# A change to a kernel

A Trainium2 kernel in raw Bass. Each change is traced through the code before it is run; then its result is given, and at the end why.

## The inputs

From the reference program:

~~~python
kernel_name = 'mk_dlrm_tower_d1_rec_r8_0800b3'
~~~

The reference program's inputs, by name, type and shape:

~~~text
r_dense_t: float32 [512, 256]
ids: int32 [512, 26]
tbl_0: float32 [1250, 64]
tbl_1: float32 [12500, 64]
tbl_2: float32 [12500, 64]
tbl_3: float32 [1250, 64]
tbl_4: float32 [1000, 64]
tbl_5: float32 [1000, 64]
tbl_6: float32 [12500, 64]
tbl_7: float32 [1250, 64]
tbl_8: float32 [1250, 64]
tbl_9: float32 [1250, 64]
tbl_10: float32 [1000, 64]
tbl_11: float32 [12500, 64]
tbl_12: float32 [1000, 64]
tbl_13: float32 [1000, 64]
tbl_14: float32 [1000, 64]
tbl_15: float32 [125000, 64]
tbl_16: float32 [1250, 64]
tbl_17: float32 [125000, 64]
tbl_18: float32 [1250, 64]
tbl_19: float32 [125000, 64]
tbl_20: float32 [12500, 64]
tbl_21: float32 [12500, 64]
tbl_22: float32 [1000, 64]
tbl_23: float32 [1000, 64]
tbl_24: float32 [12500, 64]
tbl_25: float32 [1000, 64]
W_top1: float32 [768, 512]
b_top1: float32 [512]
W_top2: float32 [512, 256]
b_top2: float32 [256]
W_top3: float32 [256, 1]
L0_rec_Wd: float32 [128, 256]
L0_rec_gd: float32 [128]
L0_rec_bd: float32 [128]
L0_rec_Ws: float32 [128, 64]
L0_rec_gs: float32 [128]
L0_rec_bs: float32 [128]
L0_rec_Wsi: float32 [32, 26]
L0_rec_gsi: float32 [32]
L0_rec_bsi: float32 [32]
L0_rec_Wl: float32 [512, 528]
L0_rec_gl: float32 [512]
L0_rec_bl: float32 [512]
~~~

## The kernel

This version passes the check below. Parts that the changes do not touch are left out, as marked.

~~~python
import numpy as np
import concourse.bass as bass
from concourse import mybir
from contextlib import ExitStack
BATCH = 512
N_SP = 26
D_SP = 64
E = 128
PROJ = 32
D_DENSE = 256
MAXD = 512
DIMS = 384
# ... lines 13 to 19 stand in the diff
CHUNKS = 4
EX = HALF // CHUNKS
SLOTS = 2 * EX // 4
COLS = EX * PROJ
LAST_OF = [((EX * (m + 1)) * N_SP - 1) // P for m in range(CHUNKS)]
PAIRS = [list(range(0 if m == 0 else LAST_OF[m - 1] + 1, LAST_OF[m] + 1)) for m in range(CHUNKS)]
NEEDS = [list(range(EX * m * N_SP // P, LAST_OF[m] + 1)) for m in range(CHUNKS)]
FIRST_EX = [P * g // N_SP for g in range(GROUPS)]
SPAN = max((P * g + P - 1) // N_SP - FIRST_EX[g] + 1 for g in range(GROUPS))
PAIR_CHUNKS = PROJ // 2 * PROJ // P
EXTRA = 2 + 2 * PROJ
GRAM = 2 + PROJ
DUP = PROJ // 2
ZB = 2 + (GRAM + DUP) * PROJ
def feature_pairs():
    k = 1 + np.arange(PAIR_CHUNKS)[:, None, None] * 4 + np.arange(4)[None, :, None]
    first = np.broadcast_to(np.arange(PROJ)[None, None, :], (PAIR_CHUNKS, 4, PROJ))
    return first.reshape(PAIR_CHUNKS, P), ((first + k) % PROJ).reshape(PAIR_CHUNKS, P), \
        np.broadcast_to(k, first.shape).reshape(PAIR_CHUNKS, P)
def example_order():
    order = np.zeros(P, np.int64)
    for b in range(P):
# ... lines 42 to 48 stand in the diff
    ctx = ExitStack()
    with ctx:
        def sb(name, shape, dt=F32):
            return ctx.enter_context(nc.sbuf_tensor(name, shape, dt))
        def bank(name, cols=512):
            return ctx.enter_context(nc.psum_tensor(name, [P, cols], F32))
        def sem(name):
            return ctx.enter_context(nc.semaphore(name))
# ... lines 57 to 78 stand in the diff
        bl = part(B, b_at, 3)
        b1 = part(B, b_at, HT)
        b2 = part(B, b_at, H2 // P)
        w3 = part(B, b_at, H2 // P)
        gb = part(B, b_at, 4 * PAIR_CHUNKS).rearrange("p (w c) -> p w c", w=4)
        gb_x = part(B, b_at, 2)[0:PROJ, :]
        hot = part(B, b_at, 3 * PAIR_CHUNKS * EXTRA).rearrange("p (w c n) -> p w c n", w=3, c=PAIR_CHUNKS)
        hot_x = part(B, b_at, 2 * EXTRA)[0:PROJ, :].rearrange("p (w n) -> p w n", w=2)
        ones = sb("ones", [P, P])
        quad = sb("quad", [P, P])
        wsc = sb("wsc", [P, P])
        ws_g = sb("ws_g", [D_SP + 1, E])
        proj = sb("proj", [P, GROUPS, SPAN, PROJ])
        wsi_c = sb("wsi_c", [N_SP, PROJ])
# ... lines 93 to 104 left out
        w2 = sb("w2", [P, HT, H2])
        bias1 = sb("bias1", [P, HT])
        bias_row = sb("bias_row", [1, H1])
        dn = sb("dn", [P, 2, BATCH])
        wd = sb("wd", [P, 2, E])
# ... lines 110 to 112 left out
        h1_dense = sb("h1_dense", [P, HT, BATCH])
        rows_t = sb("rows_t", [P, 4, P])
        prod = sb("prod", [P, 4, 2, D_SP])
# ... lines 116 to 118 left out
        mix = sb("mix", [D_SP + 1, 2, EX, PROJ])
# ... lines 120 to 122 left out
        y_inv = sb("y_inv", [P, 2 * EX])
        tok = sb("tok", [P, 2, 2 * EX, GRAM])
        grams = sb("grams", [P, GRAM, CHUNKS * SLOTS])
        zb = sb("zb", [P, ZB])
        zp = sb("zp", [P, PAIR_CHUNKS * P])
        zt = sb("zt", [P, PAIR_CHUNKS + 1, P])
        zc = sb("zc", [P, 4, P])
        z_sq = sb("z_sq", [P, 4, P])
        z_sum = sb("z_sum", [P, P])
        z_std = sb("z_std", [P, P])
        z_inv = sb("z_inv", [P, P])
        h1_pre = sb("h1_pre", [P, HT, P])
        h1 = sb("h1", [P, HT, P])
        h2 = sb("h2", [P, H2 // P, P])
        y_sb = sb("y_sb", [1, BATCH])
        p_rt = bank("p_rt")
        p_q = bank("p_q")
        p_mix = bank("p_mix")
        p_y = bank("p_y", 1024)
        p_g = bank("p_g")
        p_a = bank("p_a")
# ... lines 144 to 151 stand in the diff
            "bias_done")
        wsi_ready, wsc_ready, quad_ready, wd_ready, proj_ready, bs_ready, select_ready, x_ready = sems(
            "wsi_ready", "wsc_ready", "quad_ready", "wd_ready", "proj_ready", "bs_ready", "select_ready", "x_ready")
        dense_done, dense_out, pair_means, extra_mean, pairs_ready, wf_ready, bias_ready, top_ready = sems(
            "dense_done", "dense_out", "pair_means", "extra_mean", "pairs_ready", "wf_ready", "bias_ready", "top_ready")
        bias_out, bias_turned, share_ready = sems("bias_out", "bias_turned", "share_ready")
        gathered = sems(*[f"gathered{m}" for m in range(CHUNKS)])
        rt_done, rt_out, q_done, prod_done, q_red, q_rooted, q_inverted, rows_scaled, mix_done, mix_out = sems(
            "rt_done", "rt_out", "q_done", "prod_done", "q_red", "q_rooted", "q_inverted", "rows_scaled",
            "mix_done", "mix_out")
        y_done, y_squared, y_red, y_rooted, y_inverted, tok_made, x_put, gram_done, gram_out = sems(
            "y_done", "y_squared", "y_red", "y_rooted", "y_inverted", "tok_made", "x_put", "gram_done", "gram_out")
        z_turned, zb_made, zt_done, zt_out, zc_done, zc_out, z_squared, z_summed, zvar_done, z_rooted = sems(
            "z_turned", "zb_made", "zt_done", "zt_out", "zc_done", "zc_out", "z_squared", "z_summed", "zvar_done",
            "z_rooted")
        z_inverted, h1_done, h1_scaled, h1_summed, h1_out, h2_done, h2_out, out_done, out_put, stored = sems(
            "z_inverted", "h1_done", "h1_scaled", "h1_summed", "h1_out", "h2_done", "h2_out", "out_done", "out_put",
            "stored")
        block = ctx.enter_context(nc.Block())
        def back(t, m, k):
            return (t, m - k) if k <= m else (t - 1, m - k + CHUNKS)
        def real(t, m=0):
            return not isinstance(t, int) or 0 <= t < TILES
        def n(t, m=0):
            return CHUNKS * t + m + 1
        def free_after(eng, sem, count):
            if not isinstance(count, int) or count > 0:
                eng.wait_ge(sem, count)
        def banks(t):
            last = isinstance(t, int) and t == TILES - 1
            return (p_mix, p_rt) if last else (p_a, p_b)
        def chunk_cols(g, m):
            lo = max(FIRST_EX[g], EX * m)
            hi = min((P * g + P - 1) // N_SP, EX * m + EX - 1) + 1
            return (lo - EX * m) * PROJ, (hi - EX * m) * PROJ, lo - FIRST_EX[g], hi - FIRST_EX[g]
# ... lines 187 to 195 stand in the diff
            sp.dma_start(wx[:, :], w_dense_token).then_inc(wp_in, 16)
            sp.wait_ge(gathered[0], 32 * len(PAIRS[0]))
            for k in range(3):
                sp.dma_start(w1[:, k, :], w_top1[:, k, :]).then_inc(w1_in, 16)
            for k in range(HT // 2):
                sp.dma_start(w2[:, 2 * k:2 * k + 2, :], w_top2[:, 2 * k:2 * k + 2, :]).then_inc(w2_in, 16)
            sp.wait_ge(out_put, TILES)
            sp.dma_start(out, y_sb[:, :]).then_inc(stored, 16)
            sp.wait_ge(stored, 16)
        @block.gpsimd
        def _(pool):
            pool.wait_ge(ids_in, 16)
            pool.tensor_tensor(idx[:, :, :], ids_sb[:, 0:TILES, :],
                               ids_sb[:, TILES:TILES + 1, :].broadcast_to([P, TILES, 2 * GROUPS]), ALU.add)\
                .then_inc(idx_made, 1)
            pool.wait_ge(idx_made, 1)
            for t in range(TILES):
                for m in range(CHUNKS):
                    if t:
                        pool.wait_ge(mix_done, n(t - 1, min(m + 1, CHUNKS - 1)))
                    for g in PAIRS[m]:
                        for half in range(2):
                            c = half * GROUPS + g
                            pool.indirect_dma_start(
                                out=rows[:, g, half, :], out_offset=None, in_=table,
                                in_offset=bass.IndirectOffsetOnAxis(ap=idx[:, t, c:c + 1], axis=0))\
                                .then_inc(gathered[m], 16)
        @block.tensor
        def _(pe):
# ... lines 225 to 243 stand in the diff
                at = {0: p_y[:, 0:BATCH], 1: p_y[:, BATCH:2 * BATCH], 2: p_g[:, :], 3: p_b[:, :]}[h]
                pe.wait_ge(w1_d_in, 16)
                if h == 3:
                    pe.wait_ge(x_rooted, 1)
                for k in range(2):
                    mm = pe.matmul(at, w1_d[:, k, h * P:(h + 1) * P], dn[:, k, :], start=(k == 0), stop=(k == 1))
                mm.then_inc(dense_done, 1)
            def extra_weights(chunks):
                pe.wait_ge(select_ready, 1)
                pe.wait_ge(bias_ready, 1)
                pe.wait_ge(wp_in, 32)
                for c in chunks:
                    pe.matmul(p_b[0:EXTRA, :], m_sel[:, c, :], wp[:, c, :], start=(c == 0), stop=False)
                if PAIR_CHUNKS - 1 in chunks:
                    pe.matmul(p_b[0:EXTRA, :], m_x[:, :], wx[:, :], start=False, stop=True).then_inc(extra_done, 1)
            def top_bias():
                pe.wait_ge(dense_out, HT)
                pe.wait_ge(b_in, 16)
                pe.wait_ge(w1_in, 48)
                for k in range(3):
                    mm = pe.matmul(p_b[0:1, :], bl[:, k:k + 1], w1[:, k, :], start=(k == 0), stop=(k == 2))
                mm.then_inc(bias_done, 1)
            def turn_bias():
                pe.wait_ge(bias_out, 1)
                for h in range(HT):
                    mm = pe.matmul(p_b[:, h * P:(h + 1) * P], bias_row[:, h * P:(h + 1) * P], ones[0:1, :],
                                   start=True, stop=True)
                mm.then_inc(bias_turned, 1)
            def transpose_rows(t, m):
                pe.wait_ge(gathered[m], 32 * len(PAIRS[m]) * (t + 1))
                for i, g in enumerate(PAIRS[m]):
                    mm = pe.transpose(p_rt[:, i * P:(i + 1) * P],
                                      rows[:, g, :, :].rearrange("p h d -> p (h d)"), ident)
                mm.then_inc(rt_done, 1)
            def quad_rows(t, m):
                pe.wait_ge(rt_out, n(t, m))
                for i in range(len(PAIRS[m])):
                    mm = pe.matmul(p_q[:, i * P:(i + 1) * P], rows_t[:, i, :], quad[:, :], start=True, stop=True)
                mm.then_inc(q_done, 1)
            def mix_tables(t, m):
                pe.wait_ge(rows_scaled, n(t, m))
                for i, g in enumerate(NEEDS[m]):
                    lo, hi, j0, j1 = chunk_cols(g, m)
                    mm = pe.matmul(p_mix[:, lo:hi], rows[:, g, :, :].rearrange("p h d -> p (h d)"),
                                   proj[:, g, j0:j1, :], start=(i == 0), stop=(i == len(NEEDS[m]) - 1),
                                   skip_group_check=True)
                mm.then_inc(mix_done, 1)
            def widen(t, m):
                for half in range(2):
                    pe.wait_ge(mix_out, 2 * n(t, m) - 1 + half)
                    free_after(pe, tok_made, 2 * n(t, m) - 3 + half)
                    pe.matmul(p_y[:, half * COLS:(half + 1) * COLS], ws_g[:, :],
                              mix[:, half, :, :].rearrange("p b q -> p (b q)"), start=True, stop=True)\
                        .then_inc(y_done, 1)
            def token_products(t, m):
                pe.wait_ge(tok_made, 2 * n(t, m))
                pe.wait_ge(x_put, n(t, m))
                free_after(pe, gram_out, n(t, m) - 1)
                for b in range(2 * EX):
                    j, s = b % 4, (EX // 4) * (b // EX) + b % EX // 4
                    mm = pe.matmul(p_g[32 * j:32 * j + 32, s * GRAM:(s + 1) * GRAM], tok[:, m % 2, b, 2:GRAM],
                                   tok[:, m % 2, b, :], start=True, stop=True)
                mm.then_inc(gram_done, 1)
            def turn_features(t):
                to, to_b = banks(t)
                pe.wait_ge(zb_made, t + 1)
                if to is p_a:
                    free_after(pe, out_put, t)
                pe.transpose(to_b[0:EXTRA, 0:P], zb[:, 0:EXTRA], ident)
                pe.matmul(to_b[0:1, 0:P], ones[:, 0:1], xt[:, bass.ds(t * P, P)], start=True, stop=True)
# ... lines 314 to 341 stand in the diff
                for o in range(H2 // P):
                    for k in range(HT):
                        mm = pe.matmul(to_b[:, o * P:(o + 1) * P], w2[:, k, o * P:(o + 1) * P], h1[:, k, :],
                                       start=(k == 0), stop=(k == HT - 1))
                mm.then_inc(h2_done, 1)
            def top3(t):
                to, _ = banks(t)
                pe.wait_ge(h2_out, t + 1)
                for k in range(H2 // P):
                    mm = pe.matmul(to[0:1, 0:P], w3[:, k:k + 1], h2[:, k, :], start=(k == 0), stop=(k == 1))
                mm.then_inc(out_done, 1)
            def step(t, m):
                before, third = back(t, m, 1), back(t, m, 3)
                if real(t):
                    transpose_rows(t, m)
                if m == 0 and isinstance(t, int) and t == 0:
                    dense_share(2)
                if m == 1 and real(t - 2):
                    feature_variance(t - 2)
                if real(*before):
                    mix_tables(*before)
                if m == 0 and real(t - 2):
                    interact(t - 2)
                if m == 2 and real(t - 2):
                    top2(t - 2)
                if real(t):
                    quad_rows(t, m)
                if m == 3 and real(t - 1):
                    turn_features(t - 1)
                if real(*third):
                    token_products(*third)
                if m == 1 and real(t - 2):
                    top1(t - 2)
                if m == 2 and real(t - 2):
                    top3(t - 2)
# ... lines 377 to 382 stand in the diff
            dense_share(1)
            step(0, 0)
            dense_share(3)
            pe.wait_ge(dense_out, 2)
            step(0, 1)
            top_bias()
            pe.wait_ge(proj_ready, 2)
            step(0, 2)
            turn_bias()
            extra_weights([0, 1])
            step(0, 3)
            extra_weights([2, 3])
            step(1, 0)
            step(1, 1)
            step(1, 2)
            pe.wait_ge(x_ready, TILES)
            pe.wait_ge(wf_ready, 1)
            step(1, 3)
            pe.wait_ge(pairs_ready, PAIR_CHUNKS)
            pe.wait_ge(top_ready, 3)
            pe.wait_ge(w2_in, 32)
            with pe.Fori(2, TILES) as t:
# ... lines 405 to 429 stand in the diff
            act.wait_ge(x_var, 1)
            act.activation(x_std[:, :], p_b[:, :], ACT.Sqrt, bias=eps).then_inc(x_rooted, 1)
            def rows_out(t, m):
                act.wait_ge(rt_done, n(t, m))
                w = len(PAIRS[m]) * P
                act.activation(rows_t[:, 0:len(PAIRS[m]), :], p_rt[:, 0:w], ACT.Copy).then_inc(rt_out, 1)
            def mix_move(t, m):
                act.wait_ge(mix_done, n(t, m))
                for half in range(2):
                    act.activation(mix[0:D_SP, half, :, :].rearrange("p b q -> p (b q)"),
                                   p_mix[half * D_SP:(half + 1) * D_SP, :], ACT.Copy).then_inc(mix_out, 1)
            def row_root(t, m):
                act.wait_ge(q_red, n(t, m))
                k = len(PAIRS[m])
                act.activation(q_std[:, 0:k, :], q_var[:, 0:k, :], ACT.Sqrt, bias=eps).then_inc(q_rooted, 1)
            def gram_move(t, m):
                if m == 0:
                    free_after(act, zb_made, t)
                act.wait_ge(gram_done, n(t, m))
                act.activation(grams[:, :, m * SLOTS:(m + 1) * SLOTS].rearrange("p c s -> p s c"),
                               p_g[:, 0:SLOTS * GRAM].rearrange("p (s c) -> p s c", c=GRAM),
                               ACT.Copy).then_inc(gram_out, 1)
# ... lines 452 to 462 left out
            def token_root(t, m):
                act.wait_ge(y_red, 2 * n(t, m))
                act.activation(y_std[:, :], y_var[:, :], ACT.Sqrt, bias=eps).then_inc(y_rooted, 1)
            def dense_move(h):
                act.wait_ge(dense_done, h + 1)
                at = {0: p_y[:, 0:BATCH], 1: p_y[:, BATCH:2 * BATCH], 2: p_g[:, :], 3: p_b[:, :]}[h]
                act.activation(h1_dense[:, h, :], at, ACT.Copy).then_inc(dense_out, 1)
            def centre_extra():
                act.wait_ge(extra_mean, 1)
                act.activation(wf[:, :], p_b[0:EXTRA, :], ACT.Identity, bias=less_mean_x).then_inc(wf_ready, 1)
            def scale_pairs(c):
                act.wait_ge(pair_means, 1)
                act.wait_ge(extra_done, 1)
                act.activation(wp[:, c, :], wp[:, c, :], ACT.Identity, bias=less_mean[:, c:c + 1],
                               scale=aa[:, c:c + 1]).then_inc(pairs_ready, 1)
            def bias_move():
                act.wait_ge(bias_done, 1)
                act.activation(bias_row[:, :], p_b[0:1, :], ACT.Copy).then_inc(bias_out, 1)
            def add_bias(h):
                act.wait_ge(bias_ready, 1)
                act.activation(h1_dense[:, h, :], h1_dense[:, h, :], ACT.Identity, bias=bias1[:, h:h + 1])\
                    .then_inc(share_ready, 1)
            def scale_top(k):
                act.wait_ge(bias_done, 1)
                act.activation(w1[:, k, :], w1[:, k, :], ACT.Copy, scale=gl[:, k:k + 1]).then_inc(top_ready, 1)
            def features_out(t):
                to, to_b = banks(t)
                act.wait_ge(zt_done, t + 1)
                act.activation(zt[:, 0:PAIR_CHUNKS, :], to[:, :], ACT.Copy)
                act.activation(zt[0:EXTRA, PAIR_CHUNKS, :], to_b[0:EXTRA, 0:P], ACT.Copy).then_inc(zt_out, 1)
            def interactions_out(t):
                to, _ = banks(t)
                act.wait_ge(zc_done, t + 1)
                act.activation(zc[:, :, :], to[:, :], ACT.Copy).then_inc(zc_out, 1)
                act.wait_ge(zc_out, t + 1)
                act.activation(z_sq[:, :, :], zc[:, :, :], ACT.Square, scale=float(MAXD) ** -0.5).then_inc(z_squared, 1)
            def feature_root(t):
                _, to_b = banks(t)
                act.wait_ge(zvar_done, t + 1)
                act.activation(z_std[:, :], to_b[:, 0:P], ACT.Sqrt, bias=eps).then_inc(z_rooted, 1)
            def relu1(t):
                act.wait_ge(h1_summed, t + 1)
                act.activation(h1[:, :, :], h1_pre[:, :, :], ACT.Relu).then_inc(h1_out, 1)
            def relu2(t):
                _, to_b = banks(t)
                act.wait_ge(h2_done, t + 1)
                for o in range(H2 // P):
                    i = act.activation(h2[:, o, :], to_b[:, o * P:(o + 1) * P], ACT.Relu, bias=b2[:, o:o + 1])
                i.then_inc(h2_out, 1)
            def outputs(t):
# ... lines 513 to 519 stand in the diff
                if m == 0 and isinstance(t, int) and t == 0:
                    dense_move(2)
                if m == 1 and real(t - 2):
                    feature_root(t - 2)
                if real(*second):
                    token_root(*second)
                if real(*before):
                    mix_move(*before)
                if m == 0 and real(t - 2):
                    interactions_out(t - 2)
                if m == 2 and real(t - 2):
# ... lines 531 to 536 stand in the diff
                    gram_move(*third)
                if m == 2 and real(t - 2):
                    outputs(t - 2)
                if between:
                    between()
                if real(*before):
                    put_dense_token(*before)
                    square(*before)
                if m == 1 and real(t - 2):
                    relu1(t - 2)
            dense_move(0)
            dense_move(1)
# ... lines 549 to 560 stand in the diff
            t, u = TILES - 1, TILES - 2
            token_root(t, 2)
            mix_move(t, 3)
            gram_move(t, 1)
            put_dense_token(t, 3)
# ... lines 566 to 579 stand in the diff
            outputs(t)
        @block.vector
        def _(dve):
# ... lines 583 to 586 left out
                dve.wait_ge(dve_step, steps[0])
            dve.memset(ones[:, :], 1.0).then_inc(ones_made, 1)
# ... lines 589 to 608 stand in the diff
                                   ALU.subtract))
            def make_proj(g0, g1):
                wide = [P, g1 - g0, SPAN, PROJ]
                dve.tensor_tensor(proj[:, g0:g1, :, :], wsi_rows[:, g0:g1, :].unsqueeze(2).broadcast_to(wide),
                                  own[:, g0:g1, :].unsqueeze(3).broadcast_to(wide), ALU.mult).then_inc(proj_ready, 1)
            make_proj(0, LAST_OF[0] + 1)
            dve.wait_ge(ws_ws, 1)
            dve.tensor_tensor(quad[:, :], p_mix[:, 0:P], same_half, ALU.mult).then_inc(quad_ready, 1)
            dve.tensor_copy(ws_g[D_SP:D_SP + 1, :], bs_row)
            dve.wait_ge(col_sums, 1)
            for half in range(2):
                i = dve.tensor_copy(mix[D_SP:D_SP + 1, half, :, :],
                                    p_q[D_SP:D_SP + 1, 0:PROJ].unsqueeze(1).broadcast_to([1, EX, PROJ]))
            i.then_inc(bs_ready, 1)
            def dense_token(t):
                at = slice(t * P, (t + 1) * P)
                dve.wait_ge(x_rooted, 1)
                done(dve.reciprocal(xt[:, at], x_std[:, at]))
                done(dve.tensor_tensor(xt[:, at], xt[:, at], p_a[:, at], ALU.mult))
                dve.tensor_scalar(xt[:, at], xt[:, at], gd, bd, ALU.mult, ALU.add).then_inc(x_ready, 1)
            def selectors():
                dve.wait_ge(b_in, 16)
# ... lines 631 to 640 left out
                dve.scalar_tensor_tensor(out=m_x[:, :], in0=hot_x[:, 1, :], scalar=gb_x[:, 1:2], in1=m_x[:, :],
                                         op0=ALU.mult, op1=ALU.add).then_inc(select_ready, 1)
            def pair_sums(chunks):
                dve.wait_ge(wp_in, 32)
                for c in chunks:
                    i = dve.tensor_reduce(row_sum[:, c:c + 1], wp[:, c, :], AX.X, ALU.add)
                if PAIR_CHUNKS - 1 in chunks:
                    done(i)
                    dve.scalar_tensor_tensor(out=less_mean, in0=row_sum, scalar=-1.0 / MAXD, in1=aa, op0=ALU.mult,
                                             op1=ALU.mult).then_inc(pair_means, 1)
            def extra_sums():
                dve.wait_ge(extra_done, 1)
                done(dve.tensor_reduce(row_sum_x, p_b[0:EXTRA, :], AX.X, ALU.add))
                dve.tensor_scalar(less_mean_x, row_sum_x, -1.0 / MAXD, None, ALU.mult).then_inc(extra_mean, 1)
# ... lines 655 to 658 left out
            def scale_rows(t, m):
# ... lines 660 to 662 left out
                dve.tensor_tensor(prod[:, 0:k, :, :], p_q[:, 0:k * P].rearrange("p (g h d) -> p g h d", h=2, d=D_SP),
                                  here, ALU.mult).then_inc(prod_done, 1)
# ... lines 665 to 669 left out
                dve.tensor_tensor(here, here, q_inv[:, 0:k, :].unsqueeze(3).broadcast_to([P, k, 2, D_SP]),
                                  ALU.mult).then_inc(rows_scaled, 1)
# ... lines 672 to 677 left out
            def make_tokens(t, m):
# ... lines 679 to 682 left out
                for half in range(2):
                    b = slice(half * EX, (half + 1) * EX)
                    dve.tensor_tensor(tok[:, m % 2, b, 2:GRAM],
                                      p_y[:, half * COLS:(half + 1) * COLS].rearrange("p (b q) -> p b q", q=PROJ),
                                      y_inv[:, b].unsqueeze(2).broadcast_to([P, EX, PROJ]), ALU.mult)\
                        .then_inc(tok_made, 1)
            def features(t):
                dve.wait_ge(gram_out, n(t, CHUNKS - 1))
                free_after(dve, zt_done, t)
                dve.transpose(zb[:, 2:2 + GRAM * PROJ], grams[:, :, :].rearrange("p c s -> p (c s)"))\
                    .then_inc(z_turned, 1)
                dve.wait_ge(z_turned, 2 * t + 1)
                at = 2 + GRAM * PROJ
                dve.tensor_copy(zb[:, at:at + DUP * PROJ], zb[:, 2 + 2 * PROJ:2 + (2 + DUP) * PROJ])\
                    .then_inc(z_turned, 1)
                dve.wait_ge(z_turned, 2 * t + 2)
                base = zb[:, EXTRA + PROJ:EXTRA + PROJ + 1]
                diagonals = bass.AP(base.tensor, base.offset, [base.ap[0], [PROJ, PROJ // 2], [PROJ + 1, PROJ]])
                dve.tensor_copy(zp[:, :].rearrange("p (k q) -> p k q", q=PROJ), diagonals).then_inc(zb_made, 1)
            def sum_squares(t):
                dve.wait_ge(z_squared, t + 1)
                dve.tensor_reduce(z_sum[:, :], z_sq[:, :, :].rearrange("p o b -> p b o"), AX.X, ALU.add)\
                    .then_inc(z_summed, 1)
            def invert_deviation(t):
                dve.wait_ge(z_rooted, t + 1)
                dve.reciprocal(z_inv[:, :], z_std[:, :]).then_inc(z_inverted, 1)
            def first_layer(t):
                to, _ = banks(t)
                dve.wait_ge(z_inverted, t + 1)
                dve.wait_ge(h1_done, t + 1)
                free_after(dve, h1_out, t)
                dve.tensor_tensor(h1_pre[:, :, :], to[:, :].rearrange("p (h b) -> p h b", h=HT),
                                  z_inv[:, :].unsqueeze(1).broadcast_to([P, HT, P]), ALU.mult).then_inc(h1_scaled, 1)
# ... lines 716 to 718 left out
            def step(t, m, between=None):
                before, second = (back(t, m, k) for k in (1, 2))
                if real(*second):
                    make_tokens(*second)
                if m == 1 and real(t - 2):
                    invert_deviation(t - 2)
                if real(t):
                    scale_rows(t, m)
                if m == 0 and real(t - 2):
                    sum_squares(t - 2)
                if m == 1 and real(t - 2):
                    first_layer(t - 2)
                if m == 2 and real(t - 1):
                    features(t - 1)
                if between:
                    between()
                if real(*before):
# ... lines 736 to 752 stand in the diff
                    step(t, m)
            t, u = TILES - 1, TILES - 2
# ... lines 755 to 765 stand in the diff
    import concourse.bacc as bacc
    from concourse.bass_utils import run_bass_kernel_spmd
    x = {k: np.asarray(v) for k, v in inputs.items()}
    tables = [x[f"tbl_{k}"] for k in range(N_SP)]
    table = np.concatenate(tables, axis=0)
    starts = np.cumsum([0] + [t.shape[0] for t in tables[:-1]]).astype(np.int32)
    def cols(*parts):
        out = []
        for p in parts:
            p = np.asarray(p, np.float32).reshape(p.shape[0], -1)
            out.append(np.concatenate([p, np.zeros((P - p.shape[0], p.shape[1]), np.float32)]))
        return np.ascontiguousarray(np.concatenate(out, axis=1))
    def halves(v, k):
        return v.reshape(k, P).T
    flat = np.arange(GROUPS * P).reshape(GROUPS, P)
    of_table, of_example = flat % N_SP, flat // N_SP
    offsets = np.tile(starts[of_table].T, (1, 2))
    ids = x["ids"].reshape(TILES, 2 * GROUPS, P).transpose(2, 0, 1)
    ids = np.ascontiguousarray(np.concatenate([ids, offsets[:, None, :]], axis=1)).astype(np.int32)
    wsi, ws = x["L0_rec_Wsi"], x["L0_rec_Ws"]
# ... lines 786 to 795 stand in the diff
    wl_t = x["L0_rec_Wl"].T
    w_pairs = wl_t[i * (i - 1) // 2 + j]
    w_pairs[twice] = 0
    w_pairs = np.ascontiguousarray(w_pairs.transpose(1, 0, 2))
    tok = np.arange(PROJ) + 1
    w_dense_token = np.ascontiguousarray(wl_t[tok * (tok - 1) // 2])
    gsi, bsi = x["L0_rec_gsi"], x["L0_rec_bsi"]
    gb = np.stack([gsi[first], gsi[second], bsi[first], bsi[second]]).transpose(2, 0, 1)
    hot = np.zeros((P, 3, PAIR_CHUNKS, EXTRA), np.float32)
    for c in range(PAIR_CHUNKS):
        hot[np.arange(P), 0, c, 2 + PROJ + first[c]] = 1
        hot[np.arange(P), 1, c, 2 + PROJ + second[c]] = 1
        hot[:, 2, c, 1] = E
    hot_x = np.zeros((PROJ, 2, EXTRA), np.float32)
    hot_x[np.arange(PROJ), 0, 2 + np.arange(PROJ)] = 1
    hot_x[:, 1, 0] = 1
    setup_b = cols(x["L0_rec_gd"][:, None], x["L0_rec_bd"][:, None], halves(x["L0_rec_gl"][:DIMS], 3),
                   halves(x["L0_rec_bl"][:DIMS], 3), halves(x["b_top1"], H1 // P), halves(x["b_top2"], H2 // P),
                   halves(x["W_top3"][:, 0], H2 // P), gb, np.stack([gsi, bsi], axis=1), hot, hot_x)
    w1 = x["W_top1"]
    w1, w1_dense = (w.reshape(-1, P, H1).transpose(1, 0, 2) for w in (w1[:DIMS], w1[MAXD:]))
    w2 = x["W_top2"].reshape(H1 // P, P, H2).transpose(1, 0, 2)
# ... lines 818 to 824 stand in the diff
    args = [nc.dram_tensor(k, v.shape, mybir.dt.from_np(v.dtype), kind="ExternalInput").ap()
            for k, v in arrays.items()]
    out = nc.dram_tensor("out_y", (1, BATCH), mybir.dt.float32, kind="ExternalOutput").ap()
    dlrm_tower(nc, *args, out)
    r = run_bass_kernel_spmd(nc, [arrays], core_ids=[0])
    y = r.results[0]["out_y"].reshape(TILES, P)
    got = np.zeros((TILES, P), np.float32)
    got[:, order] = y
    return got.reshape(BATCH, 1)
~~~

## The check

Each version is built for the chip and then run in the instruction-level simulator with its race detector on. The run must end, and the outputs must be finite and agree with the reference within bounds. A version can fail by a data race, a semaphore race, a deadlock, NaN or inf, wrong values, a read of memory that it has not written, or a refusal by the build. The simulator fills memory that was never written with NaN and refuses most reads of bytes that still belong to an earlier tile.

## Change 1, to the kernel above

~~~diff
--- before.py
+++ after.py
@@ -13,7 +13,7 @@
 H1, H2 = 512, 256
 EPS = 1e-5
 P = 128
-WAKE = 10
+WAKE = 8
 TILES = BATCH // P
 HALF = P // 2
 GROUPS = HALF * N_SP // P
@@ -42,7 +42,7 @@
         half, m, i = b // HALF, b % HALF // EX, b % EX
         order[32 * (i % 4) + SLOTS * m + (EX // 4) * half + i // 4] = b
     return order
-def dlrm_tower(nc, table, ids, setup_a, setup_b, w_pairs, w_dense_token, w_top1, w_top1_dense, w_top2, dense, w_dense, out):
+def dlrm_tower(nc, table, ids, first, setup_a, setup_b, w_pairs, w_dense_token, w_top1, w_top1_dense, w_top2, dense, w_dense, out):
     F32, I32 = mybir.dt.float32, mybir.dt.int32
     ALU, ACT, AX = mybir.AluOpType, mybir.ActivationFunctionType, mybir.AxisListType
     HT = H1 // P
@@ -57,22 +57,23 @@
         ids_sb = sb("ids_sb", [P, TILES + 1, 2 * GROUPS], I32)
         idx = sb("idx", [P, TILES, 2 * GROUPS], I32)
         rows = sb("rows", [P, GROUPS, 2, D_SP])
+        F = sb("first_sb", [P, first.shape[1]])
         A = sb("setup_a_sb", [P, setup_a.shape[1]])
         B = sb("setup_b_sb", [P, setup_b.shape[1]])
-        a_at, b_at = [0], [0]
+        f_at, a_at, b_at = [0], [0], [0]
         def part(of, at, n):
             at[0] += n
             return of[:, at[0] - n:at[0]]
+        centre = part(F, f_at, P)
+        ws2 = part(F, f_at, P)
+        wsi_t = part(F, f_at, PROJ)[0:N_SP, :]
+        eps = part(F, f_at, 1)
         ident = part(A, a_at, P)
-        centre = part(A, a_at, P)
         same_half = part(A, a_at, P)
-        ws2 = part(A, a_at, P)
         gs_row = part(A, a_at, E)
         wsi_rows = part(A, a_at, GROUPS * PROJ).rearrange("p (g q) -> p g q", g=GROUPS)
         own = part(A, a_at, GROUPS * SPAN).rearrange("p (g j) -> p g j", g=GROUPS)
-        wsi_t = part(A, a_at, PROJ)[0:N_SP, :]
         bs_row = part(A, a_at, E)[D_SP:D_SP + 1, :]
-        eps = part(A, a_at, 1)
         gd = part(B, b_at, 1)
         bd = part(B, b_at, 1)
         gl = part(B, b_at, 3)
@@ -144,8 +145,8 @@
         p_b = bank("p_b")
         def sems(*names):
             return [ctx.enter_context(nc.semaphore(name)) for name in names]
-        ids_in, a_in, b_in, wp_in, w1_in, w1_d_in, w2_in, dn_in = sems(
-            "ids_in", "a_in", "b_in", "wp_in", "w1_in", "w1_d_in", "w2_in", "dn_in")
+        ids_in, first_in, a_in, b_in, wp_in, w1_in, w1_d_in, w2_in, wd_in, dn_in = sems(
+            "ids_in", "first_in", "a_in", "b_in", "wp_in", "w1_in", "w1_d_in", "w2_in", "wd_in", "dn_in")
         ones_made, tok_ones_made, dve_step, idx_made = sems("ones_made", "tok_ones_made", "dve_step", "idx_made")
         ws_centred, col_sums, ws_ws, x_proj, x_var, x_squared, x_rooted, extra_done, bias_done = sems(
             "ws_centred", "col_sums", "ws_ws", "x_proj", "x_var", "x_squared", "x_rooted", "extra_done",
@@ -187,9 +188,10 @@
         @block.sync
         def _(sp):
             sp.dma_start(ids_sb[:, :, :], ids).then_inc(ids_in, 16)
+            sp.dma_start(F[:, :], first).then_inc(first_in, 16)
+            sp.dma_start(wd[:, :, :], w_dense).then_inc(wd_in, 16)
+            sp.dma_start(dn[:, :, :], dense).then_inc(dn_in, 16)
             sp.dma_start(A[:, :], setup_a).then_inc(a_in, 16)
-            sp.dma_start(wd[:, :, :], w_dense).then_inc(dn_in, 16)
-            sp.dma_start(dn[:, :, :], dense).then_inc(dn_in, 16)
             sp.dma_start(w1_d[:, :, :], w_top1_dense).then_inc(w1_d_in, 16)
             sp.dma_start(B[:, :], setup_b).then_inc(b_in, 16)
             sp.dma_start(wp[:, :, :], w_pairs).then_inc(wp_in, 16)
@@ -225,19 +227,19 @@
             pe.wait_ge(ones_made, 1)
             for _ in range(WAKE):
                 pe.matmul(p_b[:, 0:P], ones[:, :], ones[:, :], start=True, stop=True)
-            pe.wait_ge(a_in, 16)
+            pe.wait_ge(first_in, 16)
             pe.matmul(p_rt[:, 0:P], centre, ws2, start=True, stop=True)
             pe.matmul(p_rt[:, P:2 * P], ws2, centre, start=True, stop=True).then_inc(ws_centred, 1)
             pe.wait_ge(wsi_ready, 1)
             pe.matmul(p_q[D_SP:D_SP + 1, 0:PROJ], ones[0:N_SP, 0:1], wsi_c[:, :], start=True, stop=True)\
                 .then_inc(col_sums, 1)
-            pe.wait_ge(wsc_ready, 1)
-            pe.matmul(p_mix[:, 0:P], wsc[:, :], wsc[:, :], start=True, stop=True).then_inc(ws_ws, 1)
             pe.wait_ge(wd_ready, 1)
-            pe.wait_ge(dn_in, 32)
+            pe.wait_ge(dn_in, 16)
             for k in range(2):
                 mm = pe.matmul(p_a[:, :], wd[:, k, :], dn[:, k, :], start=(k == 0), stop=(k == 1))
             mm.then_inc(x_proj, 1)
+            pe.wait_ge(wsc_ready, 1)
+            pe.matmul(p_mix[:, 0:P], wsc[:, :], wsc[:, :], start=True, stop=True).then_inc(ws_ws, 1)
             pe.wait_ge(x_squared, 1)
             pe.matmul(p_b[:, :], ones[:, :], x_sq[:, :], start=True, stop=True).then_inc(x_var, 1)
             def dense_share(h):
@@ -314,28 +316,30 @@
                 for c in range(PAIR_CHUNKS):
                     mm = pe.transpose(to[:, c * P:(c + 1) * P], zp[:, c * P:(c + 1) * P], ident)
                 mm.then_inc(zt_done, 1)
-            def interact(t):
+            def interact(t, blocks=range(4)):
                 to, _ = banks(t)
                 pe.wait_ge(zt_out, t + 1)
-                for o in range(4):
+                for o in blocks:
                     for c in range(PAIR_CHUNKS):
                         pe.matmul(to[:, o * P:(o + 1) * P], wp[:, c, o * P:(o + 1) * P], zt[:, c, :],
                                   start=(c == 0), stop=False)
                     mm = pe.matmul(to[:, o * P:(o + 1) * P], wf[:, o * P:(o + 1) * P],
                                    zt[0:EXTRA, PAIR_CHUNKS, :], start=False, stop=True)
-                mm.then_inc(zc_done, 1)
+                if 3 in blocks:
+                    mm.then_inc(zc_done, 1)
             def feature_variance(t):
                 _, to_b = banks(t)
                 pe.wait_ge(z_summed, t + 1)
                 pe.matmul(to_b[:, 0:P], ones[:, :], z_sum[:, :], start=True, stop=True).then_inc(zvar_done, 1)
-            def top1(t):
+            def top1(t, blocks=range(HT)):
                 to, _ = banks(t)
                 pe.wait_ge(zc_out, t + 1)
-                for h in range(HT):
+                for h in blocks:
                     for k in range(3):
                         mm = pe.matmul(to[:, h * P:(h + 1) * P], w1[:, k, h * P:(h + 1) * P], zc[:, k, :],
                                        start=(k == 0), stop=(k == 2))
-                mm.then_inc(h1_done, 1)
+                if HT - 1 in blocks:
+                    mm.then_inc(h1_done, 1)
             def top2(t):
                 _, to_b = banks(t)
                 pe.wait_ge(h1_out, t + 1)
@@ -377,6 +381,7 @@
                 if real(*before):
                     widen(*before)
             dense_share(0)
+            pe.wait_ge(a_in, 16)
             pe.wait_ge(quad_ready, 1)
             pe.wait_ge(bs_ready, 1)
             pe.wait_ge(proj_ready, 1)
@@ -405,25 +410,29 @@
                 for m in range(CHUNKS):
                     step(t, m)
             t, u = TILES - 1, TILES - 2
+            token_products(t, 1)
             mix_tables(t, 3)
-            token_products(t, 1)
+            interact(u, [0])
             widen(t, 3)
             token_products(t, 2)
-            interact(u)
+            interact(u, [1, 2])
             token_products(t, 3)
+            interact(u, [3])
+            turn_features(t)
             feature_variance(u)
-            top1(u)
-            turn_features(t)
+            top1(u, [0, 1])
             interact(t)
+            top1(u, [2, 3])
+            top1(t, [0, 1])
+            feature_variance(t)
+            top1(t, [2, 3])
             top2(u)
-            feature_variance(t)
-            top1(t)
             top3(u)
             top2(t)
             top3(t)
         @block.scalar
         def _(act):
-            act.wait_ge(a_in, 16)
+            act.wait_ge(first_in, 16)
             act.activation(q_std[:, 0, 0:1], eps, ACT.Sqrt)
             act.wait_ge(x_proj, 1)
             act.activation(x_sq[:, :], p_a[:, :], ACT.Square, scale=float(E) ** -0.5).then_inc(x_squared, 1)
@@ -513,7 +522,7 @@
                 to, _ = banks(t)
                 act.wait_ge(out_done, t + 1)
                 act.activation(y_sb[:, bass.ds(t * P, P)], to[0:1, 0:P], ACT.Copy).then_inc(out_put, 1)
-            def step(t, m, between=None):
+            def step(t, m, early=None, between=None):
                 before, second, third = (back(t, m, k) for k in (1, 2, 3))
                 if real(t):
                     rows_out(t, m)
@@ -531,6 +540,8 @@
                     relu2(t - 2)
                 if m == 3 and real(t - 1):
                     features_out(t - 1)
+                if early:
+                    early()
                 if real(t):
                     row_root(t, m)
                 if real(*third):
@@ -549,12 +560,12 @@
             step(0, 0)
             step(0, 1, lambda: dense_move(3))
             bias_move()
-            step(0, 2, lambda: scale_top(0))
-            step(0, 3, lambda: [scale_top(1), scale_top(2), add_bias(0)])
-            step(1, 0, lambda: [scale_pairs(0), scale_pairs(1)])
-            step(1, 1, lambda: [scale_pairs(2), add_bias(1)])
-            step(1, 2, lambda: [scale_pairs(3), centre_extra()])
-            step(1, 3, lambda: [add_bias(2), add_bias(3)])
+            step(0, 2, lambda: scale_top(0), lambda: scale_top(1))
+            step(0, 3, lambda: scale_top(2), lambda: add_bias(0))
+            step(1, 0, lambda: scale_pairs(0), lambda: scale_pairs(1))
+            step(1, 1, lambda: centre_extra(), lambda: scale_pairs(2))
+            step(1, 2, lambda: scale_pairs(3), lambda: add_bias(1))
+            step(1, 3, lambda: add_bias(2), lambda: add_bias(3))
             with act.Fori(2, TILES) as t:
                 for m in range(CHUNKS):
                     step(t, m)
@@ -566,14 +577,14 @@
             square(t, 3)
             gram_move(t, 2)
             token_root(t, 3)
+            gram_move(t, 3)
             interactions_out(u)
-            gram_move(t, 3)
+            features_out(t)
             feature_root(u)
-            features_out(t)
+            interactions_out(t)
             relu1(u)
-            interactions_out(t)
+            feature_root(t)
             relu2(u)
-            feature_root(t)
             outputs(u)
             relu1(t)
             relu2(t)
@@ -589,20 +600,21 @@
             dve.memset(tok[:, :, :, 1], 1.0)
             dve.memset(zb[:, 0:1], 0.0)
             done(dve.memset(zb[:, 1:2], 1.0))
-            dve.wait_ge(a_in, 16)
+            dve.wait_ge(first_in, 16)
             mean_t, mean_r = small[0:N_SP, 0:1], small[:, 8:8 + GROUPS]
             done(dve.tensor_reduce(mean_t, wsi_t, AX.X, ALU.add))
             done(dve.tensor_scalar(mean_t, mean_t, 1.0 / PROJ, None, ALU.mult))
             dve.tensor_scalar(wsi_c[:, :], wsi_t, mean_t, None, ALU.subtract).then_inc(wsi_ready, 1)
-            dve.wait_ge(ws_centred, 1)
-            dve.tensor_copy(wsc[:, :], p_rt[:, 0:P]).then_inc(wsc_ready, 1)
-            dve.tensor_tensor(ws_g[0:D_SP, :], p_rt[0:D_SP, P:2 * P], gs_row[0:D_SP, :], ALU.mult)
-            dve.wait_ge(dn_in, 32)
+            dve.wait_ge(wd_in, 16)
             mean_d = small[:, 24:26]
             done(dve.tensor_reduce(mean_d, wd[:, :, :], AX.X, ALU.add))
             done(dve.tensor_scalar(mean_d, mean_d, 1.0 / E, None, ALU.mult))
             dve.tensor_tensor(wd[:, :, :], wd[:, :, :], mean_d.unsqueeze(2).broadcast_to([P, 2, E]),
                               ALU.subtract).then_inc(wd_ready, 1)
+            dve.wait_ge(ws_centred, 1)
+            dve.tensor_copy(wsc[:, :], p_rt[:, 0:P]).then_inc(wsc_ready, 1)
+            dve.wait_ge(a_in, 16)
+            dve.tensor_tensor(ws_g[0:D_SP, :], p_rt[0:D_SP, P:2 * P], gs_row[0:D_SP, :], ALU.mult)
             done(dve.tensor_reduce(mean_r, wsi_rows, AX.X, ALU.add))
             done(dve.tensor_scalar(mean_r, mean_r, 1.0 / PROJ, None, ALU.mult))
             done(dve.tensor_tensor(wsi_rows, wsi_rows, mean_r.unsqueeze(2).broadcast_to([P, GROUPS, PROJ]),
@@ -736,17 +748,18 @@
                     token_variance(*before)
             dve.wait_ge(b_in, 16)
             selectors()
+            dense_token(0)
+            dense_token(1)
             step(0, 0)
-            dense_token(0)
+            dense_token(2)
             step(0, 1, lambda: make_proj(LAST_OF[0] + 1, GROUPS))
             pair_sums([0, 1])
             step(0, 2, lambda: finish_bias())
             pair_sums([2, 3])
-            step(0, 3, lambda: dense_token(1))
-            step(1, 0, lambda: dense_token(2))
-            step(1, 1, lambda: [dense_token(3), extra_sums()])
-            step(1, 2)
-            step(1, 3)
+            step(0, 3, lambda: dense_token(3))
+            step(1, 0, lambda: extra_sums())
+            for m in range(1, CHUNKS):
+                step(1, m)
             dve.wait_ge(share_ready, HT)
             with dve.Fori(2, TILES) as t:
                 for m in range(CHUNKS):
@@ -755,11 +768,11 @@
             make_tokens(t, 2)
             token_variance(t, 3)
             make_tokens(t, 3)
+            features(t)
             sum_squares(u)
-            features(t)
             invert_deviation(u)
+            sum_squares(t)
             first_layer(u)
-            sum_squares(t)
             invert_deviation(t)
             first_layer(t)
 def kernel(**inputs):
@@ -786,10 +799,10 @@
     eye = np.eye(P, dtype=np.float32)
     half_of = np.arange(P) // D_SP
     own = (of_example.T[:, :, None] == np.array(FIRST_EX)[None, :, None] + np.arange(SPAN)).astype(np.float32)
-    setup_a = cols(eye, eye - np.float32(1 / P), (half_of[:, None] == half_of) / np.float32(E),
-                   np.concatenate([ws, ws], axis=1), np.broadcast_to(x["L0_rec_gs"], (P, E)),
-                   wsi.T[of_table.T], own, wsi.T, np.broadcast_to(x["L0_rec_bs"], (P, E)),
-                   np.full((P, 1), EPS, np.float32))
+    first_in = cols(eye - np.float32(1 / P), np.concatenate([ws, ws], axis=1), wsi.T,
+                    np.full((P, 1), EPS, np.float32))
+    setup_a = cols(eye, (half_of[:, None] == half_of) / np.float32(E), np.broadcast_to(x["L0_rec_gs"], (P, E)),
+                   wsi.T[of_table.T], own, np.broadcast_to(x["L0_rec_bs"], (P, E)))
     first, second, k = feature_pairs()
     i, j = np.maximum(first, second) + 1, np.minimum(first, second) + 1
     twice = (k == PROJ // 2) & (first >= PROJ // 2)
@@ -818,7 +831,7 @@
     order = example_order()
     dense = x["r_dense_t"].reshape(TILES, P, D_DENSE)[:, order].reshape(BATCH, 2, P).transpose(2, 1, 0)
     w_dense = x["L0_rec_Wd"].reshape(E, 2, P).transpose(2, 1, 0)
-    arrays = {"table": table, "ids": ids, "setup_a": setup_a, "setup_b": setup_b, "w_pairs": w_pairs,
+    arrays = {"table": table, "ids": ids, "first": first_in, "setup_a": setup_a, "setup_b": setup_b, "w_pairs": w_pairs,
               "w_dense_token": w_dense_token, "w_top1": w1, "w_top1_dense": w1_dense, "w_top2": w2, "dense": dense, "w_dense": w_dense}
     arrays = {f"in_{k}": np.ascontiguousarray(v) for k, v in arrays.items()}
     nc = bacc.Bacc("TRN2", target_bir_lowering=False, num_devices=1)
~~~

### Trace

**Step 1. The hunks in order.**
- `WAKE` goes from 10 to 8, on p_b.
- `dlrm_tower` takes a new DRAM input `first`. A new SBUF tensor `F` holds centre, ws2, wsi_t and eps, and A shrinks.
- New semaphores `first_in` and `wd_in`; `dn_in` now counts one DMA.
- SP: F, wd, dn and then A are issued.
- PE prologue: it waits on `first_in`, the x projection moves before `ws_ws`, and `a_in` is waited on after `dense_share(0)`.
- `interact` and `top1` accept a list of blocks, with zc_done and h1_done on the last block.
- PE, ACT and DVE epilogues are reordered; p_a, p_b, p_mix, p_rt, zt, zc, z_* are shared between tiles u and t.
- ACT `step` gains `early`; setup work is redistributed on ACT and DVE.
- DVE prologue: the wd mean moves before `ws_centred`, and `dense_token` calls move earlier.
- Host: `first_in` is built, and setup_a is cut.

**Step 2. Host layout against `part`.** `first_in` is cols of centre (128), ws twice (128), wsi.T (32) and eps (1), 289 columns. The parts of F are P, P, PROJ, 1 in that order. setup_a is eye, same_half, gs, wsi rows, own, bs; the parts of A are ident, same_half, gs_row, wsi_rows, own, bs_row. These agree. The host name `first` is later bound to the feature pairs, but the array is named `first_in`, so nothing is overwritten. The dict order table, ids, first, setup_a matches the signature.

**Step 3. Is each moved operand waited for?** centre and ws2 on PE follow `pe.wait_ge(first_in, 16)`. eps on ACT follows `act.wait_ge(first_in, 16)`. wsi_t on DVE follows its `first_in` wait. gs_row, wsi_rows, own, same_half and bs_row on DVE follow `dve.wait_ge(a_in, 16)`. ident on PE is first used in `transpose_rows`, after the new `a_in` wait. wd on DVE is covered by `wd_in`; PE reads wd after `wd_ready` and dn after `dn_in` 16. Each of these semaphores has one DMA of 16, so a full count means landed data.

**Step 4. Can the prologue lock?** PE: ws_centred, col_sums after wsi_ready, x_proj after wd_ready, ws_ws after wsc_ready. DVE gives wsi_ready, wd_ready, then waits on ws_centred, then gives wsc_ready. ws_centred is issued before either PE wait, so the chain runs forward.

`dense_token(0)` and `(1)` before DVE `step(0, 0)` wait on x_rooted, which needs x_var from PE and the ACT root. PE reaches x_var without DVE's step. x_ready totals 4 by DVE `step(0, 3)`, and PE waits for 4 only before `step(1, 3)`.

**Step 5. The setup lambdas.** `scale_top(0)` runs after `bias_move`, which already waits on bias_done. `add_bias(0)` needs bias_ready from `finish_bias` in DVE `step(0, 2)`. `scale_pairs(0)` needs pair_means, given before DVE `step(0, 3)`, and extra_done, given by PE before `step(1, 0)`. `extra_sums` runs in DVE `step(1, 0)`, and `centre_extra` in ACT `step(1, 1)`. PE waits for wf_ready before `step(1, 3)`. No cycle appears. The old `step(0, 1, lambda: dense_move(3))` now lands in `early`; its dense_done 4 comes from `dense_share(3)`, ahead of PE `step(0, 1)`. The body of `finish_bias` is not shown.

**Step 6. Epilogue, progress.** t = 3, u = 2; banks(2) = p_a, p_b and banks(3) = p_mix, p_rt.

ACT `features_out(3)` waits zt_done 4, from `turn_features(3)`, which needs zb_made 4. DVE `features(3)` needs gram_out 16, given by `gram_move(3, 3)` ahead of it on ACT. `feature_variance(2)` needs z_summed 3; DVE `sum_squares(2)` follows `features(3)`. `sum_squares(3)` before `first_layer(2)` needs z_squared 4, which needs zc_done 4 from `interact(3)`, which needs zt_out 4. `first_layer(2)` needs h1_done 3 from `top1(u, [2, 3])`, whose only wait is zc_out 3, long met. Everything moves forward.

**Step 7. zt and z_sq in the new order.** Does `features_out(3)` overwrite zt while `interact(2)` still reads it? It waits for zt_done 4, set by a transpose issued after `interact(u, [3])`. The Trainium skill's TensorE page states that matmuls start and complete in program order, so those reads are over. z_sq: `interactions_out(3)` follows `feature_root(2)`, which waits for zvar_done 3 and thereby z_summed 3, so the DVE read has ended. z_sum is covered by the same chain. z_std: `feature_root(3)` follows `relu1(2)`, after `first_layer(2)` and so after the reciprocal of tile 2.

**Step 8. zc.** There is one buffer, `zc = sb("zc", [P, 4, P])`, shared by all tiles. The reader on PE is `top1`, through `zc[:, k, :]`; the writer is `act.activation(zc[:, :, :], to[:, :], ACT.Copy)`.

Is the write for tile 3 held until `top1(2)` has read everything? The PE order is now:
- `top1(u, [0, 1])`, six matmuls reading zc of tile 2;
- `interact(t)`, whose last block increments zc_done to 4;
- `top1(u, [2, 3])`, six more matmuls reading zc of tile 2, the last giving h1_done 3.

ACT reaches `interactions_out(3)` after `features_out(3)` and `feature_root(2)`. Its only wait ahead of the Copy is `act.wait_ge(zc_done, t + 1)`, that is 4, and the preceding `feature_root` wait, zvar_done 3, is met by a matmul issued before `top1(u, [0, 1])`. None of these counts comes after `top1(u, [2, 3])`. ACT's next wait that does follow those reads is `relu1(u)` on h1_summed 3, which comes behind the zc write.

So at zc_done 4 ACT is free to write all of zc, and PE is just starting `top1(u, [2, 3])`, which reads zc[:, 0:3, :]. `pe.wait_ge(zc_out, t + 1)` with t = 2 asks for 3 and is already met. Nothing orders write and reads in either direction. In the removed order, the whole of `top1(u)` stood before `interact(t)`, so zc_done 4 also meant those reads were done; splitting `top1` lost that.

**Step 9. The remaining places.** `top1(t, ...)` waits zc_out 4 and writes p_mix after ACT has read it. `feature_variance(3)` writes p_rt, read earlier by `features_out(3)`. h1 and h2 of tile 3 are written by ACT only after `outputs(2)`, which waits out_done 3. h1_pre is guarded by `free_after(dve, h1_out, t)`. `token_products(t, 1)` before `mix_tables(t, 3)` waits on tok_made, x_put and gram_out, all from work inside the loop's last step. No further conflict shows.

**Step 10. Weighing.** The single fault is on zc: ACT's Copy for tile 3 against PE's reads in `top1(u, [2, 3])`. The absence of an order holds on every schedule, so a race detector should report it whatever the timing; corrupted h1 columns 256 to 511 of tile 2 would be only a later consequence. No earlier deadlock, refusal or unwritten read was found. The forecast is a data race in SBUF.

Verdict before the run: it fails with a data race (chance of passing: 4 in 100).

### Result

The version failed with a data race.

~~~text
RaceCondition: Single-core race (core 0)
WRITE(zc) without proper synchronization with prior op READ(zc) which is PE instruction #908, but this WRITE is only synchronized with PE instructions through #904.
Prior Instruction I-1324 :  PE Matmult out=[dt.float32@p_a_set+384:[[512, 128], [1, 128]]] in=[dt.float32@zc_set:[[512, 128], [1, 128]], dt.float32@w1_set+384:[[1536, 128], [1, 128]]] start_tensor_calc=True stop_tensor_calc=False tile_size=(128, 128) tile_position=(0, 0) 
[cut]
~~~

## Trying a fix

Step 8 found it: the WRITE is the tile 3 Copy into zc. PE #908, out p_a+384, is h = 3, k = 0 of `top1(u, [2, 3])`; #904 fits the last matmul of `interact(t)`. `zc_done` must follow those reads, so only block 3 moves behind them.

~~~diff
--- before.py
+++ after.py
@@ -422,6 +422,7 @@
             feature_variance(u)
             top1(u, [0, 1])
-            interact(t)
+            interact(t, [0, 1, 2])
             top1(u, [2, 3])
+            interact(t, [3])
             top1(t, [0, 1])
             feature_variance(t)
~~~

Count 4 of `zc_done` now comes from a matmul behind every zc read of tile 2, while both splits stay. The counts are unchanged. `top1(u, [2, 3])` needs only `zc_out` 3, so no new wait cycle arises. The halves write p_a and p_mix, separate banks, and each accumulation group closes before the next begins. A second race hidden by this one is the remaining risk, with some lines left out. Chance of passing: 93 in 100.

The patched version passed the check.

The pass confirms that the reported race is gone and that no other fault shows in the simulator; the patched version was not run on a chip. The patch cures the fault. It gives up one overlap: `top1(u, [2, 3])` no longer stands beside ACT's Copy of tile 3, and PE goes from block 3 to the `zc_out` wait of `top1(t, [0, 1])`. A second zc buffer for the last tile would keep it.

## Why change 1 failed

The rule is from the code and the Trainium skill's overview page: engines are ordered only through semaphores. In the kernel before the change all of `top1(u)` stood before `interact(t)`, and since the TensorE page says that matmuls complete in program order, zc_done 4 covered its reads. A chip could compute wrong h1 columns for tile 2, depending on timing; not run.

The trace in hindsight. The trace's forecast was right, by the right cause; step 8 decided it.

Step 1 is false in "p_a, p_b, p_mix, p_rt, zt, zc, z_* are shared between tiles u and t" as to the banks: `banks` gives tile 2 p_a and p_b and tile 3 p_mix and p_rt, as step 6 then says. Step 9 is loose in "all from work inside the loop's last step": tok_made 28 and gram_out 13 come from `step(3, 3)`, but ACT calls `put_dense_token(3, 1)`, for x_put 14, in `step(3, 2)`; both are in the loop's last pass, so its finding stands.

Step 5 rested on the left-out body of `finish_bias` for bias_ready. The h1_summed increment in step 8 is also unprinted, but the finding does not need it.

The patched version moves only the last block of `interact(t)` and keeps one z_sq and one zt, so the findings of steps 4, 6 and 7 are borne out in the simulator.

To carry over. When a consumer's reads of a single buffer are split, and the work whose semaphore lets the next tile's write start now stands between the parts, check that some wait ahead of that write still covers the last part's reads.
